# A change to a kernel

A Trainium2 kernel in raw Bass. Each change is traced through the code before it is run; then its result is given, and at the end why.

## The inputs

From the reference program:

~~~python
kernel_name = 'mk_adaln_d1_jaxref_r4_df1b01'
~~~

The reference program's inputs, by name, type and shape:

~~~text
L0_attn_x: float32 [4, 2048, 512]
L0_attn_Wqkv: float32 [1536, 512]
L0_attn_bqkv: float32 [1536]
L0_attn_Wo: float32 [512, 512]
L0_attn_bo: float32 [512]
L0_ffn_gate_weight: float32 [128, 512]
L0_ffn_gate_up_proj: float32 [48, 384, 512]
L0_ffn_down_proj: float32 [48, 512, 192]
L0_ffn_old_to_new: int32 [128]
L0_c: float32 [4, 512]
L0_wmod: float32 [512, 3072]
~~~

## The kernel

This version passes the check below. Parts that the changes do not touch are left out, as marked.

~~~python
from contextlib import ExitStack
import numpy as np
import concourse.bass as bass
from concourse import mybir
F32 = mybir.dt.float32
F32R = mybir.dt.float32r
BF16 = mybir.dt.bfloat16
I32 = mybir.dt.int32
ALU = mybir.AluOpType
ACT = mybir.ActivationFunctionType
AX = mybir.AxisListType
P = 128
NB, T, C, H, HD = 4, 2048, 512, 16, 32
KT = C // P
CH = 512
NCH = T // CH
TPC = CH // P
NT = T // P
GH = P // HD
NG = H // GH
NTOK = NB * T
NOLD, NEW, TOPK = 128, 48, 8
CAP, INTER = 192, 192
HALF = CAP // 2
GATE = C + NEW
ROW = GATE + C
NROW = NTOK + CAP
EPS = 1e-5
SCALE = float(HD) ** -0.5
NEG = -1e30
FLOOR = -104.0
TURN, HELD = 8, 4
BIG = 16384.0
SA, CA1, GA, SB, CB1, GB = range(6)
K_ID, K_NEG = 0, 128
K_I48, K_A16, K_B16, K_P1, K_BD, K_DUM, K_T4, K_MH = 640, 688, 704, 720, 721, 729, 745, 749
KEPT = 753
K_U, K_ONE, K_MT = KEPT, KEPT + 128, KEPT + 256
NK = 1265
ONE = 1
# ... lines 41 to 58 left out
def rope_tables():
    d = np.arange(HD // 2, dtype=np.float32)
    theta = np.power(np.float32(10000.0), (-np.power(np.float32(2.0), d) / np.float32(HD)).astype(np.float32)).astype(np.float32)
    pos = np.arange(1, T + 1, dtype=np.float32)
    ang = (theta[:, None] * pos[None, :]).astype(np.float32)
    cos = np.cos(ang).astype(np.float32)
    sin = np.sin(ang).astype(np.float32)
    return (np.tile(np.concatenate([cos, cos]), (GH, 1)),
            np.tile(np.concatenate([-sin, sin]), (GH, 1)))
def plan():
    tiles = [(qb, c, min(CH, (qb + 1) * P - c * CH)) for qb in range(NT) for c in range(qb // TPC + 1)]
    units = [(j, kb) for j in range(NCH) for kb in range(0, TPC * (j + 1), 2)]
    return tiles, units
TILES, UNITS = plan()
NTILE, NU = len(TILES), len(UNITS)
ENDS = [max(u for u in range(NU) if UNITS[u][0] == j) for j in range(NCH)]
NPT = 8
NS1 = NS2 = 3
NCK = NCH * NG
def extent(j, k):
    r = max(k - TPC * j, 0)
    first = 0 if (j, k) == (0, 1) else r * P
    return first, (r + 1) * P - first if k >= TPC * j else 0
def front():
    def tiles(j):
        return [("max", 0, i) for i in range(NTILE) if TILES[i][0] // TPC == j]
    spread = [[] for _ in range(NCK)]
    spread[3] = tiles(0)
    spread[6], spread[7] = tiles(1)[:4], tiles(1)[4:]
    spread[8] = [("most", 0, 0), ("row", 0, 0), ("negated", 0, 0)]
    for i, step in enumerate(tiles(2)):
        spread[10 + i // 3].append(step)
    for j in range(NCH - 1):
        spread[NG * j].append(("stat", j + 1))
        for ct in range(KT):
            spread[NG * j + 1 + ct // 2].append(("turn", j + 1, ct))
    out = [("stat", 0)] + [("turn", 0, ct) for ct in range(KT)]
    for n in range(NCK):
        j, g = divmod(n, NG)
        out += [("proj", n, 0), ("proj", n, 1), ("shuffle", n), ("mul", n, 0), ("mul", n, 1)]
        if n:
            out += [("high", n - 1), ("split", n - 1)]
        out += [("vproj", j, g)] + spread[n] + [("sum", n)]
    return out + [("high", NCK - 1), ("split", NCK - 1)]
FIRST_HALF = sum(qb < NT // 2 for qb, _, _ in TILES)
LAST_CHUNK = sum(qb < NT - TPC for qb, _, _ in TILES)
TILES_FROM = 2
def stream():
    closing = [[] for _ in range(NU * H + 16)]
    beside = [[] for _ in range(NU * H)]
    for i in range(LAST_CHUNK, NTILE):
        beside[(i - LAST_CHUNK) // 4].append(("max", 0, i))
    beside[4] += [("most", 0, 1), ("row", 0, 1), ("negated", 0, 1)]
    for hh in range(1, H):
        at = NU * (hh - 1) + TILES_FROM
        for i in range(NTILE):
            beside[at + i * NU // NTILE].append(("max", hh, i))
            if i in (FIRST_HALF - 1, NTILE - 1):
                half, n = int(i >= FIRST_HALF), at + i * NU // NTILE
                beside[n + 1].append(("most", hh, half))
                beside[n + 2].insert(0, ("row", hh, half))
                closing[n + 2].append(("negated", hh, half))
    ends = {NU * hh + ENDS[j]: (hh, j) for hh in range(H) for j in range(NCH)}
    for n, (hh, j) in ends.items():
        closing[n + 2].append(("copy", hh, j, 0))
        closing[n + 3] += [("copy", hh, j, 1), ("add", hh, j)]
        if hh % GH == GH - 1:
            for i in range(TPC):
                closing[n + 6 + i].append(("inverse", hh // GH, j, i))
            closing[n + 6 + TPC].append(("scale", hh // GH, j))
    closing[NU * (H - 3)].append(("fold",))
    closing[NU * H + 2].append(("widen", 0))
    closing[NU * H + 6].append(("widen", 1))
    out = []
    for n in range(NU * H):
        out.append(("score", *divmod(n, NU)))
        if n >= 2:
            out.append(("value", *divmod(n - 2, NU)))
        out += beside[n] + closing[n]
    for n in range(NU * H, NU * H + 16):
        if n < NU * H + 2:
            out.append(("value", *divmod(n - 2, NU)))
        out += closing[n]
    return out
NV, NPT_B = NU * H, 2 * NU * H
STEPS = front() + stream()
USES = [step for step in STEPS if step[0] in ("max", "row")]
EMPTIED = {step: n + 1 for n, step in enumerate(step for step in STEPS if step[0] in ("max", "vproj"))}
FIRST = [step for step in STEPS if step[0] in ("turn", "proj", "vproj")]
N_USE, N_ROW, N_DVE, N_FIRST, N_V = len(USES), 2 * H, len(EMPTIED), len(FIRST), NT
N_QT = N_FIRST - N_V
NFB = 5
def taken_by(step):
    return [use for use in FIRST if use[0] != "vproj"].index(step) + 1
def routing():
    out = [("out", 0, t) for t in range(TPC)] + [("stat", 0), ("norm", 0)]
    for j in range(NCH):
        more = j + 1 < NCH
# ... lines 157 to 169 left out
ROUTING = routing()
TURNED = [step for step in ROUTING if step[0] in ("turn", "back", "old", "place")]
N_TURNED = len(TURNED)
def copied(n):
    return sum(step[0] != "place" for step in TURNED[:n])
class Chain:
    def __init__(self, eng, sem, per):
        self.eng, self.sem, self.per = eng, sem, per
    def begin(self, n):
        self.base, self.k = n * self.per, 0
    def link(self, ins, passed=None):
        ins.then_inc(self.sem, 1)
        self.k += 1
        self.eng.wait_ge(self.sem, ONE + self.base + self.k)
        if passed is not None:
            self.eng.sem_inc(passed, 1)
    def end(self):
        assert self.k == self.per, self.k
def adaln_block(nc, x, wqkv, bqk, bv, wo, bo, cT, wmod, gwT, o2n_col, o2n_row, wgu, wdn, cos, sin, kst, out):
    with ExitStack() as ctx:
        sems = []
        def sem(name, bumped=True):
            s = ctx.enter_context(nc.semaphore(name))
            if bumped:
                sems.append(s)
            return s
        def dram(name, shape, dt=F32):
            return nc.dram_tensor(name, shape, dt, kind="Internal").ap()
# ... lines 198 to 203 left out
        at = [0]
        def place(name, shape, dt):
            size = int(np.prod(shape[1:])) * (2 if dt == BF16 else 4)
            t = nc.alloc_sbuf_tensor_at(name, shape, dt, offset=BASE + at[0])
            at[0] += (size + 63) // 64 * 64
            return t
        BASE = (nc.sbuf_base + 63) // 64 * 64
        K = place("consts", [P, KEPT], F32)
        modc = place("modc", [P, NB, 4 * KT], F32)
        modb = place("modb", [P, 4 * KT], F32)
        Ubf = place("Ubf", [P, P], BF16)
        onesbf = place("onesbf", [P, P], BF16)
        idbf = place("idbf", [P, P], BF16)
        mtbf = place("mtbf", [P, 2 * P], BF16)
        Mold = place("Mold", [P, NEW], F32)
        Mbf = place("Mbf", [P, NEW], BF16)
        negb = place("negb", [P, NOLD], F32)
        Racc = place("Racc", [P, 6, 256], F32)
        tot = place("tot", [P, NEW], F32)
        tcol = place("tcol", [P, TPC], F32)
        PHASE = at[0]
        QK = place("QK", [P, 2, 2, T], F32R)
        V_AT = at[0]
        V = place("V", [P, 2, NT, 6, HD], F32)
        part = place("part", [P, NT, NCH], F32)
        mx = place("mx", [P, NT], F32)
        mT = place("mT", [NT // 2, 2, P], F32R)
        PT_AT = at[0]
        Pt = place("Pt", [P, NPT, CH], F32)
        OD_AT = at[0]
        od = place("od", [P, 2, 2, CH], F32)
        den = place("den", [P, T], F32)
        ot = place("ot", [P, T], F32)
        FRONT_AT = at[0]
# ... lines 238 to 241 left out
        W = place("W", [P, KT, 3, NG * P], F32)
# ... lines 243 to 265 left out
        kset = place("kset", [P, NK - KEPT], F32)
# ... lines 267 to 310 left out
        X = place("X", [HALF, HELD, 2, ROW], F32)
        Wg = place("Wg", [P, HELD, KT, 2 * INTER], F32)
        Wd = place("Wd", [HALF, HELD, 2, C], F32)
        XT = place("XT", [P, 2, 2, 2, CAP], F32)
# ... lines 315 to 318 left out
        PS = ctx.enter_context(nc.psum_tensor("PS", [P, 8, 512], F32))
        S1 = [PS[:, 0], PS[:, 1], PS[:, 2]]
        S2 = [PS[:, 3], PS[:, 4], PS[:, 5]]
        O = [PS[:, 6], PS[:, 7]]
        FB = [PS[:, 3 + i] for i in range(NFB)]
# ... lines 324 to 355 left out
        q_hi = sem("q_hi")
        q_lo = sem("q_lo")
        st_out = [sem("st_out0"), sem("st_out1")]
        v_out = [sem("v_out0"), sem("v_out1")]
        v_in = [sem("v_in0"), sem("v_in1")]
        qk_in = [[sem("qk_in%d%d" % (i, j)) for j in range(NCH)] for i in range(2)]
        s1_ready = sem("s1_ready")
        s1_dve = sem("s1_dve")
        max_all = sem("max_all")
        mt_ready = sem("mt_ready")
        mrow_in = [sem("mrow_in0"), sem("mrow_in1")]
        s2_ready = sem("s2_ready")
        exp_done = sem("exp_done")
        pv_done = sem("pv_done")
        o_free = sem("o_free")
        o_norm = sem("o_norm")
        den_inv = sem("den_inv")
        ot_ready = sem("ot_ready")
        ot_out = [sem("ot_out%d" % j) for j in range(NCH)]
        rows_in = sem("rows_in")
        y_in = [sem("y_in0"), sem("y_in1")]
        c_in = [sem("c_in0"), sem("c_in1")]
        gabo = sem("gabo")
        wo_gated = sem("wo_gated")
        xg_ready = sem("xg_ready")
        y_ps = sem("y_ps")
# ... lines 382 to 421 left out
        ENGINES = 5
        LOADED = 6 * 16
        def later(ee, u, k):
            return (ee, u + k) if u + k < TURN else (ee + 1, u + k - TURN)
        def per_expert(eng, body):
            with eng.Fori(0, NEW // TURN - 1) as ee:
                for u in range(TURN):
                    body(ee, u, TURN)
            for u in range(TURN):
                body(NEW // TURN - 1, u, TURN - 1 - u)
        def gate_up_banks(u):
            b = 2 + 2 * (u % 2)
            return [PS[0:HALF, b + i, 0:2 * CAP].rearrange("p (k s) -> p k s", k=2) for i in range(2)]
        def wait_apart(eng, sem, value):
            eng.wait_ge(sem, value if sem in (scat, *xg_in) else ONE + value)
            eng.sem_inc(passed, 1)
        def meet(eng, n):
            eng.sem_inc(passed, 1)
            eng.drain().then_inc(phase, 1)
            wait_apart(eng, phase, ENGINES * n)
        def o_part(h, j, odd, what):
            at = 2 * odd + (what + h) % 2
            return O[j % 2][at * HD:(at + 1) * HD, :]
        def values_and_ones(g, k, h):
            at = h // 2 * 3 + h % 2
            return V[:, g % 2, k, at:at + 2, :].rearrange("p a d -> p (a d)")
        block = ctx.enter_context(nc.Block())
        @block.sync
        def _(sp):
# ... lines 451 to 469 left out
            with sp.Fori(0, NB) as b:
                def load_input(j):
                    sp.dma_start(xin[j % 2][:, :, :], x[b, j].rearrange("(t p) c -> p t c", p=P)).then_inc(x_in[j % 2], 16)
# ... lines 473 to 475 left out
                def stack(hh, j, parts):
                    cols = slice(j * CH, (j + 1) * CH)
                    for blk, pair in enumerate((parts[:, 0::2], parts[:, 1:3], parts[:, 0::3])):
                        sp.dma_start(QK[blk * HD:(blk + 1) * HD, hh % 2, :, cols].bitcast(F32), pair).then_inc(qk_in[hh % 2][j], 16)
                def store_parts(n):
                    j, g = divmod(n, NG)
                    wait_apart(sp, q_lo, NCK * b + n + 1)
                    if g == 0:
                        stack(0, j, st[0:HD, n % 2].bitcast(F32))
                    sp.dma_start(qkd[b, g, :, :, j * CH:(j + 1) * CH], st[:, n % 2].bitcast(F32)).then_inc(st_out[n % 2], 16)
                def slots_of(g, tiles, heads):
                    return ((V[:, g % 2, tiles, 0, :], heads[:, :, 0:HD]),
                            (V[:, g % 2, tiles, 2:4, :].rearrange("p t a d -> p t (a d)"), heads[:, :, HD:3 * HD]),
                            (V[:, g % 2, tiles, 5, :], heads[:, :, 3 * HD:P]))
                def store_values(j):
                    wait_apart(sp, s1_dve, N_DVE * b + EMPTIED["vproj", j, TPC - 1])
                    sp.dma_start(vd[b, :, TPC * j:TPC * (j + 1), :], vst[:, j % 2]).then_inc(v_out[j % 2], 16)
                    if j == 0:
                        wait_apart(sp, ones_set, 3 * (b + 1))
                    for slot_of, heads in slots_of(0, slice(TPC * j, TPC * (j + 1)), vst[:, j % 2, :, 0:P]):
                        sp.dma_start(slot_of, heads).then_inc(v_out[j % 2], 16)
                def load_values(g):
                    if g >= 2:
                        wait_apart(sp, pv_done, NV * b + NU * GH * (g - 1))
                    for slot_of, heads in slots_of(g, slice(0, NT), vd[b, :, :, g * P:(g + 1) * P]):
                        sp.dma_start(slot_of, heads).then_inc(v_in[g % 2], 16)
                def max_row(hh, half):
                    wait_apart(sp, mt_ready, 2 * (H * b + hh) + half + 1)
                    sp.dma_start(QK[3 * HD:3 * HD + 1, hh % 2, 0, half * (T // 2):(half + 1) * (T // 2)].bitcast(F32),
                                 mT[:, half].bitcast(F32)).then_inc(mrow_in[half], 16)
                def output_weights():
                    sp.dma_start(wot[:, :, :], wo).then_inc(rows_in, 16)
                    sp.dma_start(gwt[:, :, :], gwT).then_inc(rows_in, 16)
                    sp.dma_start(rows[:, 0], modd[b, GA * C:(GA + 1) * C].partition_broadcast(P)).then_inc(rows_in, 16)
                    sp.dma_start(rows[:, 1], bo.partition_broadcast(P)).then_inc(rows_in, 16)
                def store_group(g, chunks):
                    for j in chunks:
                        wait_apart(sp, ot_ready, NCK * b + NCH * g + j + 1)
                        cols = slice(j * CH, (j + 1) * CH)
                        sp.dma_start(otd[b, g, :, cols], ot[:, cols]).then_inc(ot_out[j], 16)
# ... lines 516 to 529 left out
                for hh in range(1, H + 1):
                    g, h = divmod(hh, GH)
                    if hh >= 2:
                        wait_apart(sp, s2_ready, NPT_B * b + 2 * NU * (hh - 1))
                    if hh < H:
                        for j in range(NCH):
# ... lines 536 to 549 left out
                def load_attention(j):
                    wait_apart(sp, ot_out[j], 16 * (NG - 1) * (b + 1))
                    for g in range(NG - 1):
                        sp.dma_start(otc[:, j % 2, g], otd[b, g, :, j * CH:(j + 1) * CH]).then_inc(y_in[j % 2], 16)
                def load_tokens(j):
                    sp.dma_start(xc[:, j % 2], x[b, j].rearrange("(t p) c -> p t c", p=P)).then_inc(c_in[j % 2], 16)
# ... lines 556 to 559 left out
                def store_tokens(j):
                    ci = NCH * b + j
                    wait_apart(sp, y_used, TPC * (ci + 1))
                    sp.dma_start(out[bass.ds(ci * CH, CH), :].rearrange("(t p) c -> p t c", p=P), x1[:, j % 2]).then_inc(x1_out[j % 2], 16)
                def store_rows(j):
                    ci = NCH * b + j
                    wait_apart(sp, u_act, copied(N_TURNED) * b + copied(TURNED.index(("back", j, TPC - 1)) + 1))
                    sp.dma_start(table[bass.ds(ci * CH, CH), 0:C].rearrange("(t p) c -> p t c", p=P), h2[:, :, :]).then_inc(h2_out, 16)
                    wait_apart(sp, n_sb, ci + 1)
                    sp.dma_start(table[bass.ds(ci * CH, CH), C:GATE].rearrange("(t p) c -> p t c", p=P), gN[:, :, :]).then_inc(g_out, 16)
# ... lines 570 to 586 left out
            def weights_of(ee, u):
                sp.dma_start(Wg[:, u % HELD], wgu[TURN * ee + u]).then_inc(we_in[u % HELD], 16)
                sp.dma_start(Wd[:, u % HELD], wdn[TURN * ee + u]).then_inc(we_in[u % HELD], 16)
            for u in range(HELD):
                sp.dma_start(it[:, u, :], idxd[u * 256:u * 256 + CAP].rearrange("(f p) -> p f", p=HALF),
                             allow_slow_non_contiguous=True).then_inc(it_in[u], 16)
            for u in range(HELD - 1):
                weights_of(0, u)
            def ahead_of(ee, u, follow):
                if follow >= HELD - 1:
                    wait_apart(sp, d_ps, 2 * (TURN * ee + u))
                    weights_of(*later(ee, u, HELD - 1))
                if follow >= HELD:
                    wait_apart(sp, landed, TURN * ee + u)
                    ee, u = later(ee, u, HELD)
                    sp.dma_start(it[:, u, :],
                                 idxd[bass.ds(ee * (256 * TURN) + u * 256, CAP)].rearrange("(f p) -> p f", p=HALF),
                                 allow_slow_non_contiguous=True).then_inc(it_in[u], 16)
            per_expert(sp, ahead_of)
        @block.gpsimd
        def _(pool):
            nc.gpsimd.memset(zrow[:, :], 0.0).then_inc(zero_ready, 1)
            nc.gpsimd.memset(tot[:, :], 0.0)
            nc.gpsimd.memset(Racc[:, :, :], 0.0)
            with pool.Fori(0, NB) as b:
                meet(pool, 2 * b + 1)
                nc.gpsimd.memset(QK[3 * HD:3 * HD + 1, :, 1, :].bitcast(F32), 1.0).then_inc(ones_set, 1)
                wait_apart(pool, ones_set, 3 * b + 1)
                nc.gpsimd.memset(part[:, :, :], -3e38).then_inc(ones_set, 1)
                nc.gpsimd.memset(V[:, :, :, 1::3, :].rearrange("p g k a d -> p (g k) a d"), 1.0).then_inc(ones_set, 1)
                adds, wide = 0, (ones_set, ONE + 3 * (b + 1))
                for step in STEPS:
                    kind = step[0]
                    if kind == "stat":
                        j = step[1]
                        pool.wait_ge(var_ready, ONE + NCH * b + j + 1)
                        nc.gpsimd.tensor_tensor(rsA[:, :], rsA[:, :], K[:, K_MH:K_MH + TPC], ALU.pow).then_inc(rs_done, 1)
                    elif kind == "mul":
                        _, n, i = step
# ... lines 626 to 628 left out
                        if i == 0:
# ... lines 630 to 632 left out
                            if n >= 2:
                                pool.wait_ge(q_lo, ONE + chunk - 1)
                            nc.gpsimd.tensor_tensor(t1[:, n % 2], qraw[:, n % 2], table_of, ALU.mult).then_inc(rope_mul, 1)
                        else:
                            pool.wait_ge(q_shuf, ONE + chunk + 1)
                            nc.gpsimd.tensor_tensor(qs[:, n % 2], qs[:, n % 2], table_of, ALU.mult).then_inc(rope_mul, 1)
                        wide = (rope_mul, ONE + 2 * chunk + i + 1)
                    elif kind == "fold":
                        pool.wait_ge(o_norm, ONE + NCH * H * b + adds)
                        pool.wait_ge(rows_in, ONE + 64 * (b + 1))
                        nc.gpsimd.tensor_tensor(rows[:, 1], rows[:, 0], rows[:, 1], ALU.mult).then_inc(gabo, 1)
                        for k in range(KT):
                            nc.gpsimd.tensor_tensor(wot[:, k], wot[:, k], rows[:, 0], ALU.mult).then_inc(wo_gated, 1)
                        wide = (wo_gated, ONE + KT * (b + 1))
                    elif kind == "widen":
                        j = step[1]
                        pool.wait_ge(o_norm, ONE + NCH * H * b + adds)
                        pool.wait_ge(gabo, ONE + b + 1)
                        pool.wait_ge(c_in[j % 2], ONE + 32 * b + 16)
                        nc.gpsimd.tensor_tensor(xc[:, j % 2], xc[:, j % 2], rows[:, 1:2].broadcast_to([P, TPC, C]), ALU.add).then_inc(xg_ready, 1)
                        wide = (xg_ready, ONE + NCH * b + j + 1)
                    elif kind == "add":
                        _, hh, j = step
                        nn = NCH * hh + j
                        own, cols = slice(hh % GH * HD, (hh % GH + 1) * HD), slice(j * CH, (j + 1) * CH)
                        pool.wait_ge(*wide)
                        pool.wait_ge(o_norm, ONE + NCH * H * b + adds)
                        pool.wait_ge(o_free, ONE + NCH * H * b + nn + 1)
                        nc.gpsimd.tensor_tensor(ot[own, cols], ot[own, cols], od[own, nn % 2, 0], ALU.add)
                        nc.gpsimd.tensor_tensor(den[own, cols], den[own, cols], od[own, nn % 2, 1], ALU.add).then_inc(o_norm, 1)
                        adds += 1
                    elif kind == "scale":
                        _, g, j = step
                        cols = slice(j * CH, (j + 1) * CH)
                        pool.wait_ge(o_norm, ONE + NCH * H * b + adds)
                        pool.wait_ge(den_inv, ONE + TPC * (NCK * b + NCH * g + j + 1))
                        nc.gpsimd.tensor_tensor(ot[:, cols], ot[:, cols], den[:, cols], ALU.mult).then_inc(ot_ready, 1)
                        wide = (ot_ready, ONE + NCK * b + NCH * g + j + 1)
                meet(pool, 2 * b + 2)
                for step in ROUTING:
                    if step[0] == "stat":
                        j = step[1]
                        ci = NCH * b + j
                        pool.wait_ge(varC_ready, ONE + ci + 1)
                        nc.gpsimd.tensor_tensor(rsC[:, :], rsC[:, :], K[:, K_MH:K_MH + TPC], ALU.pow).then_inc(rsC_done, 1)
                        if j + 2 < NCH:
                            pool.wait_ge(c_in[j % 2], ONE + 32 * (b + 1))
                            nc.gpsimd.tensor_tensor(xc[:, j % 2], xc[:, j % 2], rows[:, 1:2].broadcast_to([P, TPC, C]), ALU.add).then_inc(xg_ready, 1)
            meet(pool, 2 * NB + 1)
            def gather(ee, u):
                wait_apart(pool, it_in[u], 16 * (ee + 1))
                k = u % HELD
                for f in range(2):
                    pool.indirect_dma_start(X[:, k, f, :], None, table[:, :],
                                            bass.IndirectOffsetOnAxis(ap=it[:, u, f:f + 1], axis=0)).then_inc(xg_in[k], 16)
            def serve(ee, u, follow):
                e = TURN * ee + u
                for f in range(2):
                    wait_apart(pool, z_ready, 2 * e + f + 1)
                    pool.indirect_dma_start(out[:, :], bass.IndirectOffsetOnAxis(ap=it[:, u, f:f + 1], axis=0),
                                            z[:, u % HELD, f, :], None, compute_op=ALU.add).then_inc(scat, 16)
                if follow >= HELD:
                    gather(*later(ee, u, HELD))
                wait_apart(pool, scat, 32 * TURN * ee + 32 * u + 32)
                pool.sem_inc(landed, 1)
# ... lines 698 to 702 left out
        def _(act):
            act.wait_ge(consts_in, ONE + 96)
            nc.scalar.activation(ce[:, :, :], csT[:, :, :], ACT.Exp, scale=-1.0).then_inc(silu_e, 1)
            with act.Fori(0, NB) as b:
                meet(act, 2 * b + 1)
                n0 = 0
                for step in STEPS:
# ... lines 710 to 735 left out
                    elif kind == "copy":
                        _, hh, j, odd = step
                        nn = NCH * hh + j
                        own, cols = slice(hh % GH * HD, (hh % GH + 1) * HD), slice(j * CH, (j + 1) * CH)
                        act.wait_ge(pv_done, ONE + NV * b + NU * hh + ENDS[j] + 1)
                        act.wait_ge(o_norm, ONE + NCH * H * b + max(nn - 1, 0))
                        if nn == 0:
                            act.wait_ge(q_lo, ONE + NCK * (b + 1))
                        if hh % GH == 0:
                            act.wait_ge(ot_out[j], ONE + 16 * ((NG - 1) * b + hh // GH))
                        if odd:
                            nc.scalar.activation(od[own, nn % 2, 0], o_part(hh % GH, j, 1, 0), ACT.Copy)
                            nc.scalar.activation(od[own, nn % 2, 1], o_part(hh % GH, j, 1, 1), ACT.Copy).then_inc(o_free, 1)
                        else:
                            nc.scalar.activation(ot[own, cols], o_part(hh % GH, j, 0, 0), ACT.Copy)
                            nc.scalar.activation(den[own, cols], o_part(hh % GH, j, 0, 1), ACT.Copy)
                    elif kind == "score":
                        _, hh, u = step
                        j, kb = UNITS[u]
                        for i in range(2):
                            t = 2 * (NU * hh + u) + i
                            first, _ = extent(j, kb + i)
                            act.wait_ge(s2_ready, ONE + NPT_B * b + t + 1)
                            if t >= NPT:
                                act.wait_ge(pv_done, ONE + NV * b + (t - NPT) // 2 + 1)
                            nc.scalar.activation(Pt[:, t % NPT, first:CH], S2[t % NS2][:, first:CH], ACT.Exp, scale=SCALE).then_inc(exp_done, 1)
                meet(act, 2 * b + 2)
                n = 0
                for step in ROUTING:
                    kind, j = step[:2]
                    ci = NCH * b + j
                    if kind == "norm":
                        act.wait_ge(nm_ready, ONE + ci + 1)
                        act.wait_ge(u_ready, ONE + N_TURNED * b + (TURNED.index(("turn", j - 1, KT - 1)) + 1 if j else 0))
                        for t in range(TPC):
                            nc.scalar.activation(xn[:, t, :], x1[:, j % 2, t, :], ACT.Identity, bias=nmC[:, t:t + 1], scale=rsC[:, t:t + 1]).then_inc(xn_ready, 1)
# ... lines 772 to 796 left out
            def xt_copy(ee, u):
                e = TURN * ee + u
                for i in range(2):
                    act.wait_ge(xt_ps, ONE + 2 * e + i + 1)
                    nc.scalar.activation(XT[:, u % 2, i], PS[:, i, 0:2 * CAP].rearrange("p (k s) -> p k s", k=2), ACT.Copy).then_inc(xt_sb, 1)
            def exp_gate(ee, u):
                e = TURN * ee + u
                act.wait_ge(gu_ps, ONE + 2 * e + 1)
                act.wait_ge(h_ready, ONE + e)
                nc.scalar.activation(e1[:, u % 2], gate_up_banks(u)[0], ACT.Exp, scale=-1.0).then_inc(e_ready, 1)
            def expert(ee, u, follow):
                if follow >= 1:
                    exp_gate(*later(ee, u, 1))
                if follow >= 2:
                    xt_copy(*later(ee, u, 2))
# ... lines 812 to 816 left out
        def _(pe):
# ... lines 818 to 828 left out
            with pe.Fori(0, NB) as b:
                meet(pe, 2 * b + 1)
                n0, n1 = 0, 0
                for step in STEPS:
# ... lines 833 to 872 left out
                    elif kind == "max":
# ... lines 874 to 877 left out
                        mm(s1[:, 0:w], QK[0:3 * HD, hh % 2, 0, qb * P:(qb + 1) * P], QK[0:3 * HD, hh % 2, 1, c * CH:c * CH + w],
                           start=True, stop=True).then_inc(s1_ready, 1)
                    elif kind == "row":
                        _, hh, half = step
                        pe.wait_ge(max_all, ONE + 2 * (H * b + hh) + half + 1)
                        nc.tensor.transpose(s1[0:NT // 2, 0:P], mx[:, half * (NT // 2):(half + 1) * (NT // 2)], ident).then_inc(s1_ready, 1)
                    elif kind == "score":
                        _, hh, u = step
                        j, kb = UNITS[u]
                        if kb == 0 and j % 2 == 0:
                            pe.wait_ge(mrow_in[j // 2], ONE + 16 * (H * b + hh + 1))
                            if hh == 0:
                                wait_apart(pe, ones_set, 3 * (b + 1))
                                pe.wait_ge(f_act, ONE + N_QT * (b + 1))
                                pe.wait_ge(s1_dve, ONE + N_DVE * b + EMPTIED["vproj", NCH - 1, TPC - 1])
                        for i in range(2):
                            t, k = 2 * (NU * hh + u) + i, kb + i
                            first, masked = extent(j, k)
                            if t >= NS2:
                                pe.wait_ge(exp_done, ONE + NPT_B * b + t - NS2 + 1)
                            last = mm(S2[t % NS2][:, first:CH], QK[0:3 * HD + 1, hh % 2, 1, k * P:(k + 1) * P],
                                      QK[0:3 * HD + 1, hh % 2, 0, j * CH + first:(j + 1) * CH], start=True, stop=masked == 0)
                            if masked:
                                last = mm(S2[t % NS2][:, first:first + masked], idbf[:, :], mtbf[:, 2 * P - masked:2 * P], start=False, stop=True)
                            last.then_inc(s2_ready, 1)
                    elif kind == "value":
                        _, hh, u = step
                        j, kb = UNITS[u]
                        g, n, nn = hh // GH, NU * hh + u, NCH * hh + j
                        pe.wait_ge(exp_done, ONE + NPT_B * b + 2 * n + 2)
                        if hh == 0 and kb % TPC == 0 and kb >= TPC * j:
                            pe.wait_ge(v_out[j % 2], ONE + 64 * (NCH // 2 * b + j // 2 + 1))
                        if hh % GH == 0 and g > 0 and u == 0:
                            pe.wait_ge(v_in[g % 2], ONE + 48 * ((2 * b + g // 2 + 1) if g % 2 else b + 1))
                        if kb == 0 and nn >= 2:
                            pe.wait_ge(o_free, ONE + NCH * H * b + nn - 1)
                        for i in range(2):
                            first, _ = extent(j, kb + i)
                            last = mm(O[j % 2][2 * i * HD:2 * (i + 1) * HD, first:CH], values_and_ones(g, kb + i, hh % GH),
                                      Pt[:, (2 * n + i) % NPT, first:CH], start=kb == 0, stop=kb == TPC * j + 2)
                        last.then_inc(pv_done, 1)
                meet(pe, 2 * b + 2)
# ... lines 920 to 991 left out
            def turn(ee, u):
                e = TURN * ee + u
                pe.wait_ge(xg_in[u % HELD], 32 * (TURN // HELD * ee + u // HELD + 1))
                pe.wait_ge(xt_sb, ONE + 2 * e)
                for i in range(2):
                    for kk in range(2):
                        for f in range(2):
                            ct = 2 * i + kk
                            last = nc.tensor.transpose(PS[:, i, kk * CAP + f * HALF:kk * CAP + (f + 1) * HALF],
                                                       X[:, u % HELD, f, ct * P:(ct + 1) * P], K[0:HALF, K_ID:K_ID + HALF])
                    last.then_inc(xt_ps, 1)
            def gate_up(ee, u):
                e = TURN * ee + u
                pe.wait_ge(xt_sb, ONE + 2 * e + 2)
                pe.wait_ge(we_in[u % HELD], ONE + 32 * (TURN // HELD * ee + u // HELD + 1))
                banks = gate_up_banks(u)
                for i in range(2):
                    for q in range(2):
                        for k in range(KT):
                            o = (2 * i + q) * HALF
                            last = mm(banks[i][:, q, :], Wg[:, u % HELD, k, o:o + HALF], XT[:, u % 2, k // 2, k % 2, :],
                                      start=k == 0, stop=k == KT - 1)
                    last.then_inc(gu_ps, 1)
            def down(ee, u):
                e = TURN * ee + u
                pe.wait_ge(h_ready, ONE + e + 1)
                pe.wait_ge(z_ready, ONE + 2 * e)
                for f in range(2):
                    for q in range(2):
                        last = mm(PS[0:HALF, 6 + f, :], hb[:, u % 2, q, f * HALF:(f + 1) * HALF], Wd[:, u % HELD, q, :], start=q == 0, stop=q == 1)
                    last.then_inc(d_ps, 1)
            def expert(ee, u, follow):
                if follow >= 1:
                    gate_up(*later(ee, u, 1))
                if follow >= 2:
                    turn(*later(ee, u, 2))
                down(ee, u)
# ... lines 1029 to 1032 left out
        @block.vector
        def _(dve):
            v = nc.vector
            pre = Chain(dve, prep, 20)
            pre.begin(0)
            dve.wait_ge(consts_in, ONE + 96)
            dve.wait_ge(silu_e, ONE + 1)
            pre.link(v.tensor_scalar(ce[:, :, :], ce[:, :, :], 1.0, None, ALU.add))
            pre.link(v.reciprocal(ce[:, :, :], ce[:, :, :]))
            v.tensor_tensor(csT[:, :, :], csT[:, :, :], ce[:, :, :], ALU.mult).then_inc(cs_ready, 1)
            v.tensor_copy(Ubf[:, :], kset[:, K_U - KEPT:K_U - KEPT + P])
            v.tensor_copy(onesbf[:, :], kset[:, K_ONE - KEPT:K_ONE - KEPT + P])
            v.tensor_copy(idbf[:, :], K[:, K_ID:K_ID + P])
            v.tensor_copy(mtbf[:, :], kset[:, K_MT - KEPT:K_MT - KEPT + 2 * P])
            v.tensor_copy(tcol[:, :], K[:, K_T4:K_T4 + TPC])
            pre.link(v.tensor_copy(ocf[:, :], oc[:, :]))
            pre.link(v.tensor_scalar(Mold[:, :], K[:, K_I48:K_I48 + NEW], ocf[:, :], None, ALU.is_equal))
            v.tensor_copy(Mbf[:, :], Mold[:, :])
            pre.link(v.tensor_copy(negb[:, :], orow[:, :]))
            pre.link(v.tensor_scalar(negb[:, :], negb[:, :], -1.0, NEG, ALU.is_equal, ALU.mult))
            for m in range(6):
                dve.wait_ge(mod_ps, ONE + m + 1)
                dst = mods[:, m * C:(m + 1) * C]
                if m in (CA1, CB1):
                    pre.link(v.tensor_scalar(dst, PS[0:NB, m], 1.0, None, ALU.add))
                elif m in (GA, GB):
                    pre.link(v.tensor_scalar(sgn[:, :], PS[0:NB, m], 0.0, 2.0, ALU.is_ge, ALU.mult))
# ... lines 1060 to 1073 left out
            with dve.Fori(0, NB) as b:
# ... lines 1075 to 1078 left out
                for step in STEPS:
                    kind = step[0]
                    if kind == "stat":
# ... lines 1082 to 1091 left out
                        a.link(last)
                        v.tensor_scalar(rsA[:, :], mvA[:, :, 1], EPS, None, ALU.add).then_inc(var_ready, 1)
                        dve.wait_ge(rs_done, ONE + ci + 1)
                        for t in range(TPC):
# ... lines 1096 to 1099 left out
                    elif kind == "vproj":
                        _, j, t = step
                        dve.wait_ge(valued, ONE + N_V * b + TPC * j + t + 1)
                        if t == 0:
                            dve.wait_ge(v_out[j % 2], ONE + 64 * (NCH // 2 * b + j // 2))
                        v.tensor_tensor(vst[:, j % 2, t], FB[n0 % NFB], bvg[:, :], ALU.add).then_inc(s1_dve, 1)
                        n0 += 1
                    elif kind == "shuffle":
# ... lines 1108 to 1112 left out
                    elif kind == "sum":
                        n = step[1]
                        dve.wait_ge(rope_mul, ONE + 2 * (NCK * b + n + 1))
                        v.tensor_tensor(t1[:, n % 2], t1[:, n % 2], qs[:, n % 2], ALU.add).then_inc(rope_add, 1)
                    elif kind == "split":
                        n = step[1]
# ... lines 1119 to 1121 left out
                    elif kind == "max":
# ... lines 1123 to 1128 left out
                        if cc == qb // TPC:
                            v.tensor_tensor_reduce(out=s1[:, 0:w], in0=s1[:, 0:w], in1=K[:, K_NEG + CH - w:K_NEG + CH],
                                                   scale=1.0, scalar=-3e38, op0=ALU.add, op1=ALU.max,
                                                   accum_out=part[:, qb, cc:cc + 1]).then_inc(s1_dve, 1)
                        else:
                            v.reduce_max(part[:, qb, cc:cc + 1], s1[:, 0:w], AX.X).then_inc(s1_dve, 1)
                        n1 += 1
                    elif kind == "most":
                        dve.wait_ge(s1_dve, ONE + N_DVE * b + EMPTIED[USES[n1 - 1]])
                        own = slice(step[2] * (NT // 2), (step[2] + 1) * (NT // 2))
                        v.reduce_max(mx[:, own], part[:, own, :], AX.X).then_inc(max_all, 1)
                    elif kind == "row":
                        row_at = n1
                        n1 += 1
                    elif kind == "negated":
                        _, hh, half = step
                        dve.wait_ge(mrow_in[half], ONE + 16 * (H * b + hh))
                        dve.wait_ge(s1_ready, ONE + N_USE * b + row_at + 1)
                        v.tensor_scalar(mT[:, half], S1[row_at % NS1][0:NT // 2, 0:P], -1.0, None, ALU.mult).then_inc(mt_ready, 1)
                    elif kind == "inverse":
                        _, g, j, i = step
                        cols = slice(j * CH + i * P, j * CH + (i + 1) * P)
                        dve.wait_ge(o_norm, ONE + NCH * H * b + NCH * (GH * g + GH - 1) + j + 1)
                        v.reciprocal(den[:, cols], den[:, cols]).then_inc(den_inv, 1)
                meet(dve, 2 * b + 2)
                def gates(j):
                    ci = NCH * b + j
                    ck.begin(ci)
                    dve.wait_ge(l_ps, ONE + ci + 1)
                    ck.link(v.tensor_tensor(key[:, :, :], PS[:, 4].rearrange("p (t e) -> p t e", t=TPC),
                                           negb[:, :].unsqueeze(1).broadcast_to([P, TPC, NOLD]), ALU.add))
                    ck.link(v.reduce_max(lmx[:, :], key[:, :, :], AX.X))
                    v.tensor_tensor(key[:, :, :], key[:, :, :], lmx[:, :].unsqueeze(2).broadcast_to([P, TPC, NOLD]), ALU.subtract).then_inc(key_ready, 1)
# ... lines 1162 to 1176 left out
                def renumbered(j):
                    ci = NCH * b + j
                    dve.wait_ge(n_ps, ONE + ci + 1)
                    dve.wait_ge(g_out, ONE + 16 * ci)
                    pn = PS[:, 4, 0:TPC * 96].rearrange("p (t v e) -> p t v e", t=TPC, v=2)
                    v.tensor_copy(gN[:, :, :], pn[:, :, 0, :])
                    v.tensor_copy(mN[:, :, :], pn[:, :, 1, :]).then_inc(n_sb, 1)
# ... lines 1184 to 1213 left out
                def residual(j, t):
                    ci = NCH * b + j
                    if t == 0:
                        dve.wait_ge(xg_ready, ONE + ci + 1)
                        dve.wait_ge(x1_out[j % 2], ONE + 32 * b + 16 * (j // 2))
                    dve.wait_ge(y_ps, ONE + TPC * ci + t + 1)
                    v.tensor_tensor(x1[:, j % 2, t, :], PS[:, t % 2], xc[:, j % 2, t, :], ALU.add).then_inc(y_used, 1)
                    wait_apart(dve, y_used, TPC * ci + t + 1)
                    v.bn_stats(stC[:, t, :], x1[:, j % 2, t, :]).then_inc(st_done, 1)
                def moments(j):
                    ci = NCH * b + j
                    wait_apart(dve, st_done, TPC * (ci + 1))
                    for t in range(TPC):
                        last = v.bn_aggr(mvC[:, t, :], stC[:, t, :])
                    last.then_inc(ag_done, 1)
                    dve.wait_ge(ag_done, ONE + ci + 1)
                    dve.wait_ge(xn_ready, ONE + TPC * ci)
                    v.tensor_scalar(rsC[:, :], mvC[:, :, 1], EPS, None, ALU.add).then_inc(varC_ready, 1)
                def shift(j):
                    ci = NCH * b + j
                    dve.wait_ge(rsC_done, ONE + ci + 1)
                    v.scalar_tensor_tensor(nmC[:, :], mvC[:, :, 0], -1.0, rsC[:, :], ALU.mult, ALU.mult).then_inc(nm_ready, 1)
                def collect(j):
                    ci = NCH * b + j
                    dve.wait_ge(r_ps, ONE + ci + 1)
                    v.tensor_tensor(Racc[:, :, :].rearrange("p (b g) c -> p b (g c)", g=2), Racc[:, :, :].rearrange("p (b g) c -> p b (g c)", g=2),
                                    PS[:, 5:8], ALU.add).then_inc(r_sb, 1)
                    dve.wait_ge(r_sb, ONE + ci + 1)
                for step in ROUTING:
# ... lines 1243 to 1273 left out
            def hidden(ee, u):
                e = TURN * ee + u
                ch.begin(e)
                g2, u2 = gate_up_banks(u)
                t = e1[:, u % 2]
                dve.wait_ge(e_ready, ONE + e + 1)
                ch.link(v.tensor_scalar(t, t, 1.0, None, ALU.add))
                ch.link(v.reciprocal(t, t))
                ch.link(v.tensor_tensor(t, t, g2, ALU.mult))
                dve.wait_ge(gu_ps, ONE + 2 * e + 2)
                v.tensor_tensor(hb[:, u % 2], t, u2, ALU.mult).then_inc(h_ready, 1)
                ch.end()
            def scaled(ee, u):
                e = TURN * ee + u
                k = u % HELD
                dve.wait_ge(xg_in[k], 32 * (TURN // HELD * ee + u // HELD + 1))
                v.tensor_copy(wv[:, u % 2, :], X[:, k, :, bass.ds(C + TURN * ee + u, 1)].rearrange("p f o -> p (f o)")).then_inc(wv_ready, 1)
                dve.wait_ge(wv_ready, ONE + e + 1)
                dve.wait_ge(landed, ONE + e)
                for f in range(2):
                    dve.wait_ge(d_ps, ONE + 2 * e + f + 1)
                    v.scalar_tensor_tensor(z[:, k, f, :], PS[0:HALF, 6 + f, :], wv[:, u % 2, f:f + 1], X[:, k, f, GATE:ROW], ALU.mult, ALU.mult).then_inc(z_ready, 1)
            def expert(ee, u, follow):
                if follow >= 1:
                    hidden(*later(ee, u, 1))
                scaled(ee, u)
            hidden(0, 0)
            per_expert(dve, expert)
_INS = ("x", "wqkv", "bqk", "bv", "wo", "bo", "cT", "wmod", "gwT", "o2n_col", "o2n_row", "wgu", "wdn", "cos", "sin", "kst")
def laid_out(L0_attn_x, L0_attn_Wqkv, L0_attn_bqkv, L0_attn_Wo, L0_attn_bo, L0_ffn_gate_weight, L0_ffn_gate_up_proj,
             L0_ffn_down_proj, L0_ffn_old_to_new, L0_c, L0_wmod):
    def rows_first(w, n):
        return w.reshape(-1, P, n).transpose(1, 0, 2)
# ... lines 1307 to 1328 left out
def kernel(**inputs):
    from concourse import bacc
    from concourse.bass_utils import run_bass_kernel_spmd
    nc = bacc.Bacc("TRN2", target_bir_lowering=False, num_devices=1)
    arrays = laid_out(**inputs)
    args = [nc.dram_tensor(n, arrays[n].shape, mybir.dt.from_np(arrays[n].dtype), kind="ExternalInput").ap() for n in _INS]
    out = nc.dram_tensor("out", (NROW, C), F32, kind="ExternalOutput").ap()
    adaln_block(nc, *args, out)
    r = run_bass_kernel_spmd(nc, [arrays], core_ids=[0])
    return r.results[0]["out"][:NTOK].reshape(NB, T, C)
~~~

## The check

Each version is built for the chip and then run in the instruction-level simulator with its race detector on. The run must end, and the outputs must be finite and agree with the reference within bounds. A version can fail by a data race, a semaphore race, a deadlock, NaN or inf, wrong values, a read of memory that it has not written, or a refusal by the build. The simulator fills memory that was never written with NaN and refuses most reads of bytes that still belong to an earlier tile.

## Change 1, to the kernel above

~~~diff
--- before.py
+++ after.py
@@ -72,6 +72,7 @@
 TILES, UNITS = plan()
 NTILE, NU = len(TILES), len(UNITS)
 ENDS = [max(u for u in range(NU) if UNITS[u][0] == j) for j in range(NCH)]
+CUT = [kb >= TPC * j for j, kb in UNITS]
 NPT = 8
 NS1 = NS2 = 3
 NCK = NCH * NG
@@ -132,6 +133,8 @@
     out = []
     for n in range(NU * H):
         out.append(("score", *divmod(n, NU)))
+        if CUT[n % NU]:
+            out.append(("cut", *divmod(n, NU)))
         if n >= 2:
             out.append(("value", *divmod(n - 2, NU)))
         out += beside[n] + closing[n]
@@ -141,6 +144,7 @@
         out += closing[n]
     return out
 NV, NPT_B = NU * H, 2 * NU * H
+N_CUT = 2 * sum(CUT) * H
 STEPS = front() + stream()
 USES = [step for step in STEPS if step[0] in ("max", "row")]
 EMPTIED = {step: n + 1 for n, step in enumerate(step for step in STEPS if step[0] in ("max", "vproj"))}
@@ -213,8 +217,6 @@
         modb = place("modb", [P, 4 * KT], F32)
         Ubf = place("Ubf", [P, P], BF16)
         onesbf = place("onesbf", [P, P], BF16)
-        idbf = place("idbf", [P, P], BF16)
-        mtbf = place("mtbf", [P, 2 * P], BF16)
         Mold = place("Mold", [P, NEW], F32)
         Mbf = place("Mbf", [P, NEW], BF16)
         negb = place("negb", [P, NOLD], F32)
@@ -366,6 +368,7 @@
         mrow_in = [sem("mrow_in0"), sem("mrow_in1")]
         s2_ready = sem("s2_ready")
         exp_done = sem("exp_done")
+        cut_done = sem("cut_done")
         pv_done = sem("pv_done")
         o_free = sem("o_free")
         o_norm = sem("o_norm")
@@ -651,6 +654,17 @@
                         pool.wait_ge(c_in[j % 2], ONE + 32 * b + 16)
                         nc.gpsimd.tensor_tensor(xc[:, j % 2], xc[:, j % 2], rows[:, 1:2].broadcast_to([P, TPC, C]), ALU.add).then_inc(xg_ready, 1)
                         wide = (xg_ready, ONE + NCH * b + j + 1)
+                    elif kind == "cut":
+                        _, hh, u = step
+                        j, kb = UNITS[u]
+                        pool.wait_ge(o_norm, ONE + NCH * H * b + adds)
+                        for i in range(2):
+                            t = 2 * (NU * hh + u) + i
+                            first, masked = extent(j, kb + i)
+                            pool.wait_ge(exp_done, ONE + NPT_B * b + t + 1)
+                            corner = Pt[:, t % NPT, first:first + masked]
+                            nc.gpsimd.affine_select(corner, corner, pattern=[[1, masked]], compare_op=ALU.is_ge, fill=0.0, base=P - masked, channel_multiplier=-1).then_inc(cut_done, 1)
+                        wide = (cut_done, ONE + N_CUT * b + 2 * (sum(CUT) * hh + sum(CUT[:u + 1])))
                     elif kind == "add":
                         _, hh, j = step
                         nn = NCH * hh + j
@@ -892,19 +906,19 @@
                                 pe.wait_ge(s1_dve, ONE + N_DVE * b + EMPTIED["vproj", NCH - 1, TPC - 1])
                         for i in range(2):
                             t, k = 2 * (NU * hh + u) + i, kb + i
-                            first, masked = extent(j, k)
+                            first, _ = extent(j, k)
                             if t >= NS2:
                                 pe.wait_ge(exp_done, ONE + NPT_B * b + t - NS2 + 1)
-                            last = mm(S2[t % NS2][:, first:CH], QK[0:3 * HD + 1, hh % 2, 1, k * P:(k + 1) * P],
-                                      QK[0:3 * HD + 1, hh % 2, 0, j * CH + first:(j + 1) * CH], start=True, stop=masked == 0)
-                            if masked:
-                                last = mm(S2[t % NS2][:, first:first + masked], idbf[:, :], mtbf[:, 2 * P - masked:2 * P], start=False, stop=True)
-                            last.then_inc(s2_ready, 1)
+                            mm(S2[t % NS2][:, first:CH], QK[0:3 * HD + 1, hh % 2, 1, k * P:(k + 1) * P],
+                               QK[0:3 * HD + 1, hh % 2, 0, j * CH + first:(j + 1) * CH], start=True, stop=True).then_inc(s2_ready, 1)
                     elif kind == "value":
                         _, hh, u = step
                         j, kb = UNITS[u]
                         g, n, nn = hh // GH, NU * hh + u, NCH * hh + j
-                        pe.wait_ge(exp_done, ONE + NPT_B * b + 2 * n + 2)
+                        if CUT[u]:
+                            pe.wait_ge(cut_done, ONE + N_CUT * b + 2 * (sum(CUT) * hh + sum(CUT[:u + 1])))
+                        else:
+                            pe.wait_ge(exp_done, ONE + NPT_B * b + 2 * n + 2)
                         if hh == 0 and kb % TPC == 0 and kb >= TPC * j:
                             pe.wait_ge(v_out[j % 2], ONE + 64 * (NCH // 2 * b + j // 2 + 1))
                         if hh % GH == 0 and g > 0 and u == 0:
@@ -1042,8 +1056,6 @@
             v.tensor_tensor(csT[:, :, :], csT[:, :, :], ce[:, :, :], ALU.mult).then_inc(cs_ready, 1)
             v.tensor_copy(Ubf[:, :], kset[:, K_U - KEPT:K_U - KEPT + P])
             v.tensor_copy(onesbf[:, :], kset[:, K_ONE - KEPT:K_ONE - KEPT + P])
-            v.tensor_copy(idbf[:, :], K[:, K_ID:K_ID + P])
-            v.tensor_copy(mtbf[:, :], kset[:, K_MT - KEPT:K_MT - KEPT + 2 * P])
             v.tensor_copy(tcol[:, :], K[:, K_T4:K_T4 + TPC])
             pre.link(v.tensor_copy(ocf[:, :], oc[:, :]))
             pre.link(v.tensor_scalar(Mold[:, :], K[:, K_I48:K_I48 + NEW], ocf[:, :], None, ALU.is_equal))
~~~

### Trace

1. Hunks in order.
- `CUT`: a flag per unit, true where `kb >= TPC * j`.
- `stream()`: a `("cut", hh, u)` step directly after such a score.
- `N_CUT = 2 * sum(CUT) * H`: cuts per batch.
- SBUF tensors `idbf` and `mtbf` are removed; later offsets move down.
- New semaphore `cut_done`.
- Pool: a "cut" branch running in-place `affine_select` on `Pt[:, t % NPT, first:first + masked]`, then setting `wide`.
- PE score: the mask matmul into S2 (banks 3 to 5) goes; one matmul with `stop=True` remains.
- PE value: cut units wait on `cut_done` instead of `exp_done`.
- Vector: the two copies filling `idbf` and `mtbf` are removed.

2. Counts. TPC=4, and UNITS has 2, 4, 6, 8 units for j=0..3, so NU=20. The units with `kb >= 4*j` are kb=4j and 4j+2, two per chunk, so sum(CUT)=8 and N_CUT=2*8*16=256. Both members k=4j+r and r+1 satisfy `k >= TPC * j`, so `masked` is never 0 in a cut, and a non-cut unit has k at most 4j-1 in both members. No masked block is missed.

3. Geometry. S2 and Pt hold keys on partitions and queries on columns. For j=1, k=6: r=2, first=256, masked=128, base=0; the test is c - p >= 0, and query 512+256+c against key 768+p is exactly causal. For (0,1): first=0, masked=256, base=-128; the test c - 128 - p >= 0 matches query c against key 128+p. For (3,15): first=384, masked=128, ending at CH=512. Columns right of the corner are all later queries, so they need no mask.

4. Does the (0,1) accumulation still start over every column? `start=kb == 0` holds for both members, and the second writes partitions 64 to 127 of O from column 0. Its columns 0 to 127 are filled with 0.0 by the cut, so numerator and denominator receive zeros there. This closes on base=-128.

5. Can the exponential now overflow? The row bias is the maximum over causal keys, because "max" adds `K_NEG` before reducing. A future key can therefore exceed it, giving exp of a positive number, where the old mask prevented that. In fp32, inf requires SCALE times the excess to be above about 88, with SCALE about 0.177, so an excess near 500. The select replaces the value rather than multiplying it, so even a huge value does not reach the matmul. Input magnitudes are not printed; q and k come from normalised rows, so such an excess looks improbable. A small risk remains.

6. Semaphore values. At b=0, hh=0, u=0 the cuts raise `cut_done` by 2, and the value waits ONE+2*(0+1)=ONE+2. For u=19 of hh=0 the sum is 8, so ONE+16. For hh=7, u=2 (j=1, kb=0, not cut) the value waits on `exp_done` as before. At b=3, hh=15, u=19 the value is ONE+768+256=ONE+1024, which equals the total of 4*256. `cut_done` comes from `sem(...)` with bumping, so ONE fits. Apart from that bump, only Pool increments it. No semaphore race appears.

7. Ordering on Pt. Pool waits `exp_done` at NPT_B*b+t+1 before touching slot t%8, so the ACT write has completed. PE waits for both cuts of its unit, and each cut implies its exp. ACT reuses a slot only after `pv_done` at (t-8)//2+1, which follows the value that followed the cut. For t=8 that is value unit 0, which required cut unit 0. Closed.

8. Neighbours on Pool. The Trainium skill's GPSIMD page states that consecutive Pool instructions are not a barrier between the Q7 cores. The cut reads and writes the same partitions in place, bytes last written by ACT, so no core needs another's output. Two consecutive cuts use different slots. A cut waits `o_norm` for all preceding adds; a following add waits `pool.wait_ge(*wide)`, now `cut_done` at the exact running total. "scale" and "fold" after a cut touch `ot`, `den`, `wot` and `rows`, none of them Pt. The earlier `wide` is replaced by a later Pool instruction: does an add after "scale" lose its guard on `ot`? An add reads and rewrites `ot` only in its own partitions, and ACT's copies lie between it and the scale. Moreover ACT waits `ot_out[j]`, which follows `ot_ready`, before the first head of a group copies into that chunk. The add waits `o_free` from those copies, so the scale is complete. For "fold", the buffers are not those of the add.

9. Deadlock. Pool, ACT, PE and Vector walk STEPS. Cut n waits on exp n, a step just before it, and on earlier adds. Value n-2 stands after cut n-2. Exp n waits on value n-4, placed at step n-2. Copies wait on adds two outputs back, also earlier. "fold" at n=260 waits `rows_in`, which SP issues on unseen lines. Cut (13,1) at n=261 now sits behind it. Previously add (13,0) sat behind it as well, copy (13,2) needed that add, and ACT would then have held up the rest of head 13. SP's gate after `hh=14` asks only for the scores of heads 0 to 12, all before step 260. The printed head gates close no cycle, although the exact location of `output_weights` is left out.

10. "widen" waits `c_in`, but stands at NU*H+2, after the last cut. Other engines dispatch by `elif` on the kind; the printed branches do not catch "cut", and USES, EMPTIED and FIRST select kinds by name.

11. Legality. `affine_select` on Pool reads and writes SBUF F32; the PSUM ban does not apply. The pattern [[1, masked]] matches the corner's free shape, and the largest corner, 256 columns, lies inside a slot of 512. Pt stays F32 as ACT writes it, so the matmul operand is of the same type.

12. Removed tensors. The printed users of `idbf` and `mtbf` were the mask matmul and the two vector copies, all removed. Neither copy was a `pre.link`, so the chain's 20 stands. Use on left-out lines cannot be settled. The space shrinks by 768 bytes per partition.

13. PE score. S2 is written by one `start=True` matmul over first:CH, and ACT reads exactly first:CH. Reuse still waits `exp_done` at t-3+1. The bank order is intact.

14. Weighing: no certain fault is found. The riskiest new access is Pool's in-place write of Pt between exp and value, closed by its `exp_done` wait and PE's `cut_done` wait. Residual risks are exp overflow before the select and hidden users of the removed names. The forecast is a pass.

Verdict before the run: it passes the check (chance of passing: 84 in 100).

### Result

The version produced NaN or inf.

~~~text
NonfiniteError: dt.float32@PS_set+1536:[[4096, 128], [1, 512]]_acted has 81 nonfinite elements, 0.12359619140625%
~~~

## Trying a fix

Step 5's exp overflow is the fault: PS offset 1536 is bank 3, S2[0], and "acted" marks ScalarE's Exp output there, with 81 of 65536 elements nonfinite. Uncausal scores need a ceiling before Exp; VectorE can write PSUM, while Pool's `affine_select` cannot and comes too late.

~~~diff
--- before.py
+++ after.py
@@ -370,4 +370,5 @@
         exp_done = sem("exp_done")
         cut_done = sem("cut_done")
+        capped = sem("capped")
         pv_done = sem("pv_done")
         o_free = sem("o_free")
@@ -771,4 +772,6 @@
                             first, _ = extent(j, kb + i)
                             act.wait_ge(s2_ready, ONE + NPT_B * b + t + 1)
+                            if CUT[u]:
+                                act.wait_ge(capped, ONE + N_CUT * b + 2 * (sum(CUT) * hh + sum(CUT[:u])) + i + 1)
                             if t >= NPT:
                                 act.wait_ge(pv_done, ONE + NV * b + (t - NPT) // 2 + 1)
@@ -1153,4 +1156,13 @@
                         row_at = n1
                         n1 += 1
+                    elif kind == "cut":
+                        _, hh, u = step
+                        j, kb = UNITS[u]
+                        for i in range(2):
+                            t = 2 * (NU * hh + u) + i
+                            first, masked = extent(j, kb + i)
+                            dve.wait_ge(s2_ready, ONE + NPT_B * b + t + 1)
+                            corner = S2[t % NS2][:, first:first + masked]
+                            v.tensor_scalar(corner, corner, 256.0, None, ALU.min).then_inc(capped, 1)
                     elif kind == "negated":
                         _, hh, half = step
~~~

A corner score of at most 256 gives Exp an argument near 45, which is finite; causal scores stay near or below zero and pass unchanged. Exp waits for `capped`, so PE's reuse of the bank through `exp_done` also follows the cap. VectorE's new waits point only to earlier steps. The risks are one more semaphore, a cycle through left-out lines and a fault in `affine_select` not yet reached. A pass is likely. Chance of passing: 85 in 100.

The patched version passed the check.

The run confirms that the cap keeps Exp finite; the patched version was not run on a chip. The patch cures the fault and keeps Pool's `affine_select` and the removal of the mask matmul. Its cost is a VectorE instruction between PE and ACT for each member of a cut unit: Exp now also waits for VectorE. There ACT's `s2_ready` wait is redundant, since `capped` follows it. No run tested 256.0 against another ceiling.

## Why change 1 failed

The deciding rule comes from the code: a subtracted maximum bounds only the scores it was taken over. The row bias in `QK` is the negated maximum over causal keys, and Exp leaves fp32 above an excess near 502. Before the change the `idbf`/`mtbf` matmul masked the future keys' scores in PSUM ahead of Exp.

On a chip (not run) the bad corner elements are read only by the select before PE's `cut_done` wait. If the select replaces them with 0.0, outputs are likely unharmed, but whether it does so for an infinite input is unsettled.

The trace in hindsight. Step 5 met the fault and let it go: it worked out the excess and closed with "such an excess looks improbable". That rested on "q and k come from normalised rows". Normalising the input does not by itself bound the projections by `wqkv` or the dot product of rotated q and k, and no printed line bounds the score.

Its second reason, that the select "replaces the value rather than multiplying it", concerned the value matmul. The check also rejects inf in an intermediate, here the Exp result before the select runs.

The magnitude was not printed, so certainty was not available, but step 14 should have ranked this well above a residual risk. The counts in steps 2 and 6 hold on a recount, and the patched version relies on the same counts for `capped`.

To carry over. When a causal mask moves from before Exp to after it, check whether the subtracted row maximum still covers every element that Exp reads. If it covers only unmasked keys, a later select does not prevent an infinite intermediate.
